# Transformer decoder layer: self-attention, cross-attention and quantised feed-forward

A Trainium2 kernel in raw Bass, and a series of changes to it. Each change is traced through the code, then its result is given.

The kernel runs a decoder layer over 8 batches, each with 8 steps over pairs of heads. `over_batches` gives every compute engine the same sequence of steps: PE does matmuls and transposes into eight PSUM banks, ACT exponentials and copies, DVE maxima, norms and subtractions, and the pool engine probability scaling and bias adds. Semaphores with running counts order all accesses across engines; no scheduler adds any. After the last batch, the tail finishes the cross-attention, quantises the normalised activations `xrT`, and runs two F16 matmul stages through `x_qT` and `h_q`. There the score, pT and other banks are used again under new names such as `h_banks` and `yT_banks`.

## The inputs

The reference program's inputs, by name, type and shape:

~~~text
x: float32 [8, 256, 128]
ctx_1024: float32 [8, 512, 128]
L0_attn_norm_scale: float32 [128]
L0_attn_wq: float32 [128, 16, 64]
L0_attn_wk: float32 [128, 16, 64]
L0_attn_wv: float32 [128, 16, 64]
L0_attn_w_out: float32 [16, 64, 128]
L0_attn_b_out: float32 [128]
L0_xattn_Wk: float32 [128, 128]
L0_xattn_Wv: float32 [128, 128]
L0_xattn_bv: float32 [128]
L0_xattn_Wq: float32 [128, 128]
L0_xattn_bq: float32 [128]
L0_xattn_Wo: float32 [128, 128]
L0_xattn_bo: float32 [128]
L0_ffn_w1: float32 [512, 128]
L0_ffn_b1: float32 [512]
L0_ffn_w2: float32 [128, 512]
L0_ffn_b2: float32 [128]
~~~

## The kernel

This version passes the check below. Parts that the changes do not touch are left out, as marked.

~~~python
from contextlib import ExitStack
import concourse.bass as bass
from concourse import mybir
F32 = mybir.dt.float32
F32R = mybir.dt.float32r
F16 = mybir.dt.float16
ALU = mybir.AluOpType
ACT = mybir.ActivationFunctionType
X_AXIS = mybir.AxisListType.X
P = 128
LN_EPS = 1e-5
RMS_EPS = 1e-6
QUANT_EPS = 1e-8
ROUND = 1.5 * 2.0**23
HALF_BASE = 1024.0
ROUND_HALF = ROUND + 0x6400
PLACE = {(0, 0): "TC", (1, 0): "TH", (1, 1): "V0", (2, 0): "V1", (2, 1): "TX", (3, 0): "QX",
         (3, 1): "SX0", (4, 0): "SX1", (4, 1): "PX0", (5, 0): "PX1", (5, 1): "UX", (6, 0): "OX",
         (6, 1): "V2", (7, 0): "V3"}
PREPARE = ["TH", "V0", "V1", "V2", "V3"]
LAST_PLACE = {k: t for k, t in PLACE.items() if t not in PREPARE}
LAST_PLACE.update({(1, 0): "R0", (1, 1): "R1", (2, 0): "R2", (6, 1): "TL"})
PLACES = {"first": {k: t for k, t in PLACE.items() if t in PREPARE}, "mid": PLACE, "last": LAST_PLACE}
TASKS = {kind: [places[k] for k in sorted(places)] for kind, places in PLACES.items()}
TASKS["start"] = PREPARE
PAIRED = ["TC", "TH", "TX", "QX", "TL"]
def decoder_layer(nc, x, ctx_in, norm_scale, wq, wk, wv, w_out, b_out, xWk, xWv, xbv, xWq, xbq,
                  xWo, xbo, w1, b1, w2, b2, out):
    B, S, D = x.shape
    H, E = wq.shape[1], wq.shape[2]
    SC = ctx_in.shape[1]
    F = w1.shape[0]
    QT = S // P
    CT = SC // P
    FT = F // P
    PAIRS = H // 2
    NT = B * QT
    assert D == P and 2 * E == P and PAIRS == 8 and QT == 2 and CT == 4 and B == 8 and FT == 4
    XSCALE = float(D) ** -0.5
    CHUNKS = NT // 4
    LAST = B - 1
    def before(kind, b, counted):
        per = {k: sum(t in counted for t in tasks) for k, tasks in TASKS.items()}
        if kind == "start":
            return 0
        if kind == "first":
            return per["start"]
# ... lines 48 to 51 left out
    def side_before(kind, b):
        return before(kind, b, [*PREPARE, *LAST_PLACE.values()])
    def side_index(kind, b, task):
        return side_before(kind, b) + TASKS[kind].index(task)
    def pair_index(kind, b, task):
        return before(kind, b, PAIRED) + [t for t in TASKS[kind] if t in PAIRED].index(task)
    def wait(eng, sem, value):
        if isinstance(value, int) and value <= 0:
            return
        eng.wait_ge(sem, value)
    with ExitStack() as ctx:
        def sb(name, shape, dt=F32):
            return ctx.enter_context(nc.sbuf_tensor(name, shape, dt))
        def bank(name):
            return ctx.enter_context(nc.psum_tensor(name, [P, 512], F32))
        def sem(name):
            return ctx.enter_context(nc.semaphore(name))
# ... lines 69 to 130 left out
        uT = sb("uT", [P, S])
        x2_all = sb("x2_all", [P, NT, D])
        xn3_all = sb("xn3_all", [P, NT, D])
        max3 = sb("max3", [P, B])
        xrT = sb("xrT", [P, NT * P])
        w1_sb = sb("w1_sb", [P, FT, D])
        w2_sb = sb("w2_sb", [P, F])
# ... lines 138 to 142 left out
        w_t = sb("w_t", [P, 2 * F])
        w1_q = sb("w1_q", [P, FT, D], F16)
        w2_q = sb("w2_q", [P, FT, P], F16)
        w1_qT = sb("w1_qT", [P, FT, P], F16)
        w2_qT = sb("w2_qT", [P, FT, D], F16)
        w_sum = sb("w_sum", [P, FT + 1])
        w_off = sb("w_off", [P, FT + 1])
        b_w = sb("b_w", [P, FT + 1])
        b_t = sb("b_t", [P, FT + 1])
        b_col = sb("b_col", [P, FT + 1])
        s1_col = sb("s1_col", [P, FT])
        h_scale = sb("h_scale", [P, FT])
        s2_col = sb("s2_col", [P, 1])
        s2_diag = sb("s2_diag", [P, P])
        fmax = sb("fmax", [P, 2])
        gmax = sb("gmax", [P, 2])
        s_act = sb("s_act", [P, 2])
        s_inv = sb("s_inv", [P, 2])
        x_qT = xrT[:].bitcast(F16).rearrange("p (t half) -> p t half", half=2)[:, :, 0]
        h_q = big[:].bitcast(F16).rearrange("p (c t half) -> p c t half", c=FT, half=2)[:, :, :, 0]
        h_max = sb("h_max", [P, FT, CHUNKS])
        h_maxs = sb("h_maxs", [P, FT, CHUNKS])
        y_sb = xn3_all[:].rearrange("p (n t) d -> p n t d", n=CHUNKS)
        score_bank = [bank("score0"), bank("score1")]
        pT_bank = [bank("pT0"), bank("pT1")]
        q_bank = bank("q_bank")
        side_bank = bank("side_bank")
        o_bank = bank("o_bank")
        acc_bank = bank("acc_bank")
        weight_banks = [*score_bank, *pT_bank]
        a_banks = [q_bank, o_bank, acc_bank, score_bank[0]]
        wq_bank = q_bank[:].bitcast(F16)
        h_banks = [*score_bank, *pT_bank]
        yT_banks = [q_bank, o_bank]
        y_banks = [side_bank, score_bank[0]]
        load_x = [sem("load_x_even"), sem("load_x_odd")]
        load_c = [sem("load_c_even"), sem("load_c_odd")]
        load_scale = sem("load_scale")
# ... lines 181 to 253 left out
        w_sum_done = sem("w_sum_done")
        w_off_done = sem("w_off_done")
        last_xT_raw = sem("last_xT_raw")
        last_xT_hi = sem("last_xT_hi")
# ... lines 258 to 263 left out
        last_px_raw = sem("last_px_raw")
        last_px_even = sem("last_px_even")
        last_px_odd = sem("last_px_odd")
        last_ux_raw = sem("last_ux_raw")
        last_ux_done = sem("last_ux_done")
        last_ox_raw = sem("last_ox_raw")
        last_x2_done = sem("last_x2_done")
        xr_raw = sem("xr_raw")
        xr_done = sem("xr_done")
        b_t_done = sem("b_t_done")
        b1_done = sem("b1_done")
        b2_done = sem("b2_done")
        s1_done = sem("s1_done")
        xq_even = sem("xq_even")
        xq_odd = sem("xq_odd")
        h_maxs_done = sem("h_maxs_done")
        h_scale_done = sem("h_scale_done")
        s2_done = sem("s2_done")
        diag_done = sem("diag_done")
        hq_act = sem("hq_act")
        hq_dve = sem("hq_dve")
        yT_raw = sem("yT_raw")
        yT_done = sem("yT_done")
        y_raw = sem("y_raw")
        def by_act(n, c):
            return c == FT - 1 or (c == FT - 2 and n % 2 == 1)
        def over_batches(eng, step):
            for j in range(PAIRS):
                step("first", 0, 0, -1, j)
            with eng.Fori(0, (B - 2) // 2) as i:
                for j in range(PAIRS):
                    step("mid", i * 2 + 1, 1, i, j)
                for j in range(PAIRS):
                    step("mid", i * 2 + 2, 0, i, j)
            for j in range(PAIRS):
                step("last", LAST, LAST % 2, (LAST - 1) // 2, j)
        def ahead(kind, j, pairs):
            return not (kind == "last" and j + pairs >= PAIRS)
        def side_at(kind, j, place):
            return PLACES[kind].get((j, place))
        block = ctx.enter_context(nc.Block())
        @block.sync
        def _(sp):
            def load_rows(b, parity):
                wait(sp, xn1_done, b - 1)
                wait(sp, xb_done, b - 1)
                sp.dma_start(x_sb[:, parity], x[bass.ds(b, 1)].rearrange("a (t p) d -> p (a t) d", p=P)
                             ).then_inc(load_x[parity], 16)
            def load_context(b, parity):
                wait(sp, ln_stats[2], b - 1)
                sp.dma_start(c_sb[:, parity], ctx_in[bass.ds(b, 1)].rearrange("a (t p) d -> p (a t) d", p=P)
                             ).then_inc(load_c[parity], 16)
# ... lines 316 to 340 left out
        def _(pe):
            def three_passes(dst, lhs_hi, lhs_lo, rhs_hi, rhs_lo):
                nc.tensor.matmul(dst, lhs_hi, rhs_hi, start=True, stop=False)
                nc.tensor.matmul(dst, lhs_hi, rhs_lo, start=False, stop=False)
                return nc.tensor.matmul(dst, lhs_lo, rhs_hi, start=False, stop=True)
            def project_q(pair, hp):
                for r in range(2):
                    a = (slice(None), pair // 4, r, pair % 4)
                    last = three_passes(q_bank[:, r * S:(r + 1) * S], a_hi[a], a_lo[a], ht_hi[:, hp], ht_lo[:, hp])
                last.then_inc(q_raw, 1)
            def scores(r, parity, hp):
                for t in range(QT):
                    q = (slice(None), parity, r, slice(t * P, (t + 1) * P))
                    last = three_passes(score_bank[r][:, t * S:(t + 1) * S], q_hi[q], q_lo[q],
                                        ht_hi[:, hp], ht_lo[:, hp])
                last.then_inc(score_raw, 1)
            def turn_probs(r, slot):
                for kt in range(QT):
                    for t in range(QT):
                        last = nc.tensor.transpose(pT_bank[r][:, kt * S + t * P:kt * S + (t + 1) * P],
                                                   prob[:, slot, t, kt * P:(kt + 1) * P], ident[:])
                last.then_inc(pT_raw, 1)
# ... lines 363 to 419 left out
            def step(kind, b, parity, i, j):
                g = b * PAIRS + j
                more_q, more_scores = ahead(kind, j, 3), ahead(kind, j, 2)
                hp = parity if j < PAIRS - 2 else 1 - parity
                if more_scores:
                    pe.wait_ge(q_lo_done, g + 3)
                if more_q:
                    project_q((j + 3) % PAIRS, parity if j < PAIRS - 3 else 1 - parity)
                if more_scores:
                    pe.wait_ge(exp_done, 2 * g + 3)
                    scores(0, j % 2, hp)
                pe.wait_ge(prob_done, 2 * g + 1)
                wait(pe, pT_done, 2 * g - 1)
                turn_probs(0, 2 * j % 8)
                if task := side_at(kind, j, 0):
                    side(kind, b, 1 - parity, i, task)
                if more_scores:
                    pe.wait_ge(exp_done, 2 * g + 4)
                    scores(1, j % 2, hp)
                pe.wait_ge(prob_done, 2 * g + 2)
                wait(pe, pT_done, 2 * g)
                turn_probs(1, 2 * j % 8 + 1)
                if not (kind == "first" and j < 1):
                    if j == 1:
                        pe.wait_ge(side_free, side_before(kind, b))
                    wait(pe, o_done, g - 1)
                    slot = 2 * (j - 1) % 4
                    values((j - 1) % PAIRS, (slot, slot + 1), 1 - parity if j == 0 else parity)
                if not (kind == "first" and j < 2):
                    if j == 2:
                        wait(pe, x1_done, b)
                    pe.wait_ge(o_done, g - 1)
                    project_out((j - 2) % PAIRS)
                if task := side_at(kind, j, 1):
                    side(kind, b, 1 - parity, i, task)
                if kind == "last" and j == 6:
                    pe.wait_ge(q_lo_done, B * PAIRS)
                    pe.wait_ge(w_q_done, 2)
                    for c in range(FT):
                        nc.tensor.transpose(wq_bank[:, c * P:(c + 1) * P], w1_q[:, c, :], ident16[:])
                    for c in range(FT):
                        last = nc.tensor.transpose(wq_bank[:, F + c * P:F + (c + 1) * P], w2_q[:, c, :], ident16[:])
                    last.then_inc(wqT_raw, 1)
# ... lines 463 to 472 left out
            for half in range(2):
                pe.wait_ge(wqT_done, half + 1)
                pe.wait_ge(wkT_done, half + 1)
                for r in range(2):
                    for k in range(4):
# ... lines 478 to 532 left out
            for t in range(QT):
# ... lines 534 to 536 left out
                last.then_inc(last_px_raw, 1)
            pe.wait_ge(xr_done, 1)
            for t, (bank_u, turned) in enumerate(((q_bank, last_px_even), (side_bank, last_px_odd))):
                pe.wait_ge(turned, 1)
                for kt in range(CT):
                    last = nc.tensor.matmul(bank_u[:, 0:P], c_sb[:, LAST % 2, kt, :], x_pT[:, kt, t, :],
                                            start=(kt == 0), stop=(kt == CT - 1))
                last.then_inc(last_ux_raw, 1)
            for t, bank_o in enumerate((o_bank, acc_bank)):
                pe.wait_ge(last_ux_done, t + 1)
                nc.tensor.matmul(bank_o[:, 0:D], uT[:, t * P:(t + 1) * P], e_sb[:], start=True, stop=True
                                 ).then_inc(last_ox_raw, 1)
            def spread_max(n, dst):
                pe.wait_ge(fmax_done, n + 1)
                nc.tensor.matmul(dst, fmax[:, n:n + 1].to_broadcast([P, P]), ident[:], start=True, stop=True
                                 ).then_inc(gmax_raw, 1)
            pe.wait_ge(xn3_done, B)
            for t in range(QT):
                last = nc.tensor.transpose(pT_bank[0][:, t * P:(t + 1) * P], xn3_all[:, NT - 2 + t, :], ident[:])
            last.then_inc(xr_raw, 1)
            spread_max(0, acc_bank[:, P:2 * P])
            pe.wait_ge(xr_done, 2)
            for n in range(CHUNKS):
                pe.wait_ge((xq_even, xq_odd)[n % 2], n // 2 + 1)
                for c in range(FT):
                    m = n * FT + c
                    wait(pe, h_done, m - 3)
                    nc.tensor.matmul(h_banks[c][:], w1_qT[:, c, :], x_qT[:, n * 512:(n + 1) * 512],
                                     start=True, stop=True).then_inc(h_raw, 1)
            spread_max(1, acc_bank[:, 2 * P:3 * P])
            pe.wait_ge(h_done, CHUNKS * FT)
            def scale_back(n):
                pe.wait_ge(yT_done, n + 1)
                wait(pe, y_done, n - 1)
                for k in range(4):
                    last = nc.tensor.matmul(y_banks[n % 2][:, k * P:(k + 1) * P],
                                            xrT[:, (4 * n + k) * P:(4 * n + k + 1) * P], s2_diag[:], start=True, stop=True)
                last.then_inc(y_raw, 1)
            for n in range(CHUNKS):
                pe.wait_ge(hq_act, (3 * n + 1) // 2 + 1)
                pe.wait_ge(hq_dve, 4 * (n + 1) - (3 * n + 1) // 2 - 1)
                wait(pe, yT_done, n - 1)
                for c in range(FT):
                    last = nc.tensor.matmul(yT_banks[n % 2][:], w2_qT[:, c, :], h_q[:, c, n * 512:(n + 1) * 512],
                                            start=(c == 0), stop=(c == FT - 1))
                last.then_inc(yT_raw, 1)
# ... lines 583 to 588 left out
        def _(act):
            def copy(dst, src, **kw):
                return nc.scalar.activation(dst, src, ACT.Copy, **kw)
            def split_hi(parity):
                return copy(q_hi[:, parity].rearrange("p r q -> p (r q)"), q_bank[:]).then_inc(q_hi_done, 1)
            def exps(r, slot):
                for t in range(QT):
                    last = nc.scalar.activation(prob[:, slot, t, :], score_bank[r][:, t * S:(t + 1) * S], ACT.Exp,
                                                bias=negmax[:, slot, t:t + 1], scale=1.0,
                                                accum_out=rowsum[:, slot, t:t + 1])
                last.then_inc(exp_done, 1)
            def side(kind, b, p, task):
# ... lines 601 to 609 left out
                if task == "TH":
                    copy(ht_hi[:, p], side_bank[:, 0:S]).then_inc(side_hi, 1)
                elif task in ("TC", "TL"):
                    copy(cT_hi[:], side_bank[:]).then_inc(side_hi, 1)
                elif task == "TX":
                    copy(x2T_hi[:], side_bank[:, 0:S]).then_inc(side_hi, 1)
                elif task == "QX":
                    nc.scalar.activation(qx_hi[:], side_bank[:, 0:S], ACT.Identity, bias=qx_bias[:]).then_inc(side_hi, 1)
                elif task[0] == "R":
                    n = int(task[1])
                    nc.scalar.activation(xrT[:, n * 512:(n + 1) * 512], side_bank[:], ACT.Relu).then_inc(side_free, 1)
                elif task[0] == "V":
                    t, half = int(task[1]) // 2, int(task[1]) % 2
                    copy(v_sb[:, p, t, half * 512:half * 512 + 512], side_bank[:]).then_inc(side_free, 1)
                elif task[:2] == "PX":
                    copy(x_pT[:, :, int(task[2]), :], side_bank[:].rearrange("p (k q) -> p k q", q=P)
                         ).then_inc(side_free, 1)
                else:
                    copy(uT[:], side_bank[:, 0:S]).then_inc(side_free, 1)
            def step(kind, b, parity, i, j):
                g = b * PAIRS + j
                more_scores = ahead(kind, j, 2)
                if ahead(kind, j, 3):
                    act.wait_ge(q_raw, g + 4)
                    split_hi((j + 3) % 2)
                if more_scores:
                    act.wait_ge(max_done, 2 * g + 5)
                    exps(0, (2 * j + 4) % 8)
                if task := side_at(kind, j, 0):
                    side(kind, b, 1 - parity, task)
                if more_scores:
                    act.wait_ge(max_done, 2 * g + 6)
                    exps(1, (2 * j + 5) % 8)
                if not (kind == "first" and j < 1):
                    act.wait_ge(o_raw, g)
                    copy(oT[:, (j - 1) % 2], o_bank[:, 0:S]).then_inc(o_done, 1)
                if task := side_at(kind, j, 1):
                    side(kind, b, 1 - parity, task)
                if kind == "last" and j == 4:
                    act.wait_ge(w_inv_done, 1)
                    for c in range(FT):
                        copy(w_t[:, c * D:(c + 1) * D], w1_sb[:, c, :], bias=ROUND, scale=w_inv[:, c:c + 1])
                    copy(w_t[:, F:2 * F], w2_sb[:], bias=ROUND, scale=w_inv[:, FT:FT + 1]).then_inc(w_t_done, 1)
                if kind == "last" and j == 7:
                    act.wait_ge(wqT_raw, 1)
                    copy(w1_qT[:].rearrange("p c f -> p (c f)"), wq_bank[:, 0:F]).then_inc(wqT8_done, 1)
                    copy(w2_qT[:].rearrange("p c f -> p (c f)"), wq_bank[:, F:2 * F]).then_inc(wqT8_done, 1)
            act.dma_start(scale_d[:], norm_scale.rearrange("(p a) -> p a", a=1)).then_inc(load_scale, 16)
            act.dma_start(wk_sb, wk.rearrange("d h e -> d (h e)")).then_inc(load_wk, 16)
# ... lines 659 to 667 left out
            act.wait_ge(load_wk, 16)
            copy(wk_sb, wk_sb, scale=scale_d[:]).then_inc(wk_scaled, 1)
            side("start", -1, 0, "TH")
            for half in range(2):
                act.wait_ge(wT_raw, 2 * half + 2)
                copy(wkT[:, 4 * half:4 * half + 4, :], weight_banks[2 * half + 1][:].rearrange("p (j d) -> p j d", d=P)
                     ).then_inc(wkT_done, 1)
            for n in range(4):
                act.wait_ge(a_raw, n + 1)
                copy(a_hi[:, n // 2, n % 2], a_banks[n][:].rearrange("p (j d) -> p j d", d=P)).then_inc(a_hi_done, 1)
            act.wait_ge(load_wv, 16)
            copy(wv_hi[:], wv_sb, scale=scale_d[:]).then_inc(wv_hi_done, 1)
            act.wait_ge(q_raw, 1)
            split_hi(0)
# ... lines 682 to 694 left out
            act.wait_ge(xw_raw, 1)
            copy(c_hi[:], pT_bank[0][:, 0:D], scale=XSCALE).then_inc(c_hi_done, 1)
            side("start", -1, 0, "V2")
            side("start", -1, 0, "V3")
            over_batches(act, step)
            act.wait_ge(o_raw, B * PAIRS)
            copy(oT[:, (PAIRS - 1) % 2], o_bank[:, 0:S]).then_inc(o_done, 1)
            act.wait_ge(xr_raw, 1)
            nc.scalar.activation(xrT[:, (NT - 4) * P:(NT - 2) * P], side_bank[:, 0:S], ACT.Relu).then_inc(xr_done, 1)
            act.wait_ge(last_xT_raw, 1)
            copy(x2T_hi[:], q_bank[:, 0:S]).then_inc(last_xT_hi, 1)
            act.wait_ge(last_qx_raw, 1)
            nc.scalar.activation(qx_hi[:], o_bank[:, 0:S], ACT.Identity, bias=qx_bias[:]).then_inc(last_qx_hi, 1)
            for t in range(QT):
                act.wait_ge(x_max_done, 2 * LAST + t + 1)
                nc.scalar.activation(x_prob[:, t, :], score_bank[t][:], ACT.Exp, bias=x_negmax[:, t:t + 1], scale=1.0,
                                     accum_out=x_rowsum[:, t:t + 1]).then_inc(last_exp_done, 1)
            act.wait_ge(last_px_raw, 2)
            copy(x_pT[:, :, 1, :], pT_bank[1][:].rearrange("p (k q) -> p k q", q=P)).then_inc(last_px_odd, 1)
            for t, bank_u in enumerate((q_bank, side_bank)):
                act.wait_ge(last_ux_raw, t + 1)
                copy(uT[:, t * P:(t + 1) * P], bank_u[:, 0:P]).then_inc(last_ux_done, 1)
            act.wait_ge(xr_raw, 2)
            nc.scalar.activation(xrT[:, (NT - 2) * P:NT * P], pT_bank[0][:, 0:S], ACT.Relu).then_inc(xr_done, 1)
            act.wait_ge(s_inv_done, 1)
            copy(xrT[:, 512:1024], xrT[:, 512:1024], bias=ROUND_HALF, scale=s_inv[:, 0:1]).then_inc(xq_odd, 1)
            act.wait_ge(b1_done, 1)
            for n in range(CHUNKS):
                for c in range(FT):
                    act.wait_ge(h_raw, n * FT + c + 1)
                    nc.scalar.activation(h_sb[:, c, n * 512:(n + 1) * 512], h_banks[c][:], ACT.Relu,
                                         bias=b_col[:, c:c + 1], scale=1.0).then_inc(h_done, 1)
            act.wait_ge(h_scale_done, 1)
            for n in range(CHUNKS):
                for c in range(FT):
                    if by_act(n, c):
                        part = h_sb[:, c, n * 512:(n + 1) * 512]
                        copy(part, part, bias=ROUND_HALF,
                             scale=h_scale[:, c:c + 1]).then_inc(hq_act, 1)
            act.wait_ge(b2_done, 1)
            for n in range(CHUNKS):
                act.wait_ge(yT_raw, n + 1)
                nc.scalar.activation(xrT[:, n * 512:(n + 1) * 512], yT_banks[n % 2][:], ACT.Identity,
                                     bias=b_col[:, FT:FT + 1], scale=1.0).then_inc(yT_done, 1)
        @block.vector
        def _(dve):
            def subtract(dst, whole, hi):
                return nc.vector.tensor_tensor(dst, whole, hi.bitcast(F32), ALU.subtract)
            def split_lo(parity):
                subtract(q_lo[:, parity].rearrange("p r q -> p (r q)"), q_bank[:],
                         q_hi[:, parity].rearrange("p r q -> p (r q)")).then_inc(q_lo_done, 1)
            def maxima(r, slot):
                nc.vector.tensor_reduce(negmax[:, slot], score_bank[r][:].rearrange("p (t k) -> p t k", k=S), X_AXIS,
                                        ALU.max, negate=True).then_inc(max_done, 1)
            def invert_sums(slot):
                nc.vector.reciprocal(rinv[:, slot], rowsum[:, slot]).then_inc(rinv_done, 1)
            def keep_turned(r, slot):
                nc.vector.tensor_copy(pT[:, slot].rearrange("p k q -> p (k q)"), pT_bank[r][:]).then_inc(pT_done, 1)
            def statistics(k, src, n):
                for t in range(QT):
                    last = nc.vector.bn_stats(stats[k][:, t, :], src[t])
                last.then_inc(ln_stats[k], 1)
                dve.wait_ge(ln_stats[k], n)
            def aggregate(k, n, mul, add):
                for t in range(QT):
                    last = nc.vector.bn_aggr(mv[k][:, t, :], stats[k][:, t, :])
                last.then_inc(ln_mv[k], 1)
                dve.wait_ge(ln_mv[k], n)
                nc.vector.tensor_scalar(veps[k][:], mv[k][:, :, 1], mul, add, ALU.mult, ALU.add).then_inc(ln_veps[k], 1)
            FIRST_NORM = (1.0 + RMS_EPS, RMS_EPS * LN_EPS)
            PLAIN_NORM = (1.0, LN_EPS)
            def normalise(k, dst, src, n, done):
                dve.wait_ge(ln_rstd[k], n)
                for t in range(QT):
                    last = nc.vector.tensor_scalar(dst[t], src[t], mv[k][:, t, 0:1], rstd[k][:, t:t + 1],
                                                   ALU.subtract, ALU.mult)
                last.then_inc(done, 1)
            def tiles(t3):
                return [t3[:, t, :] for t in range(QT)]
            def batch_tiles(rows, b):
                return [rows[:, bass.ds((b - 1) * QT + t, 1), :].rearrange("p a d -> p (a d)") for t in range(QT)]
            def x2_of(b):
                return batch_tiles(x2_all, b)
            def residual(b, p):
                wait(dve, x1b_done, b - 1)
                dve.wait_ge(acc_raw, b)
                dve.wait_ge(xb_done, b)
                nc.vector.tensor_tensor(x1_sb[:], acc_bank[:, 0:S].rearrange("p (t d) -> p t d", d=D), xb_sb[:, p],
                                        ALU.add).then_inc(x1_done, 1)
                dve.wait_ge(x1_done, b)
                statistics(1, tiles(x1_sb), b)
# ... lines 786 to 823 left out
            def weights(j):
# ... lines 825 to 830 left out
                elif j == 3:
                    dve.wait_ge(w_abs_done, 2)
                    nc.vector.tensor_scalar(w_s[:], w_abs[:], QUANT_EPS, 1.0 / 127.0, ALU.max, ALU.mult).then_inc(w_s_done, 1)
                    dve.wait_ge(w_s_done, 1)
                    nc.vector.reciprocal(w_inv[:], w_s[:]).then_inc(w_inv_done, 1)
                elif j == 5:
                    dve.wait_ge(w_t_done, 1)
                    nc.vector.tensor_scalar(w1_q[:].rearrange("p c d -> p (c d)"), w_t[:, 0:F], ROUND, None, ALU.subtract
                                            ).then_inc(w_q_done, 1)
                    nc.vector.tensor_scalar(w2_q[:], w_t[:, F:2 * F].rearrange("p (f c) -> p c f", c=FT), ROUND, None,
                                            ALU.subtract).then_inc(w_q_done, 1)
                elif j == 6:
                    dve.wait_ge(w_q_done, 2)
                    nc.vector.tensor_reduce(w_sum[:, 0:FT], w1_q[:], X_AXIS, ALU.add).then_inc(w_sum_done, 1)
                    nc.vector.tensor_reduce(w_sum[:, FT:FT + 1], w2_q[:].rearrange("p c f -> p (c f)"), X_AXIS, ALU.add
                                            ).then_inc(w_sum_done, 1)
                elif j == 7:
                    dve.wait_ge(w_sum_done, 2)
                    nc.vector.tensor_scalar(w_off[:], w_sum[:], HALF_BASE, None, ALU.mult).then_inc(w_off_done, 1)
                    nc.vector.tensor_tensor(b_w[:, 0:FT], b1_sb[:], w_inv[:, 0:FT], ALU.mult).then_inc(w_off_done, 1)
                    nc.vector.tensor_tensor(b_w[:, FT:FT + 1], b2_sb[:], w_inv[:, FT:FT + 1], ALU.mult).then_inc(w_off_done, 1)
            def step(kind, b, parity, i, j):
                g = b * PAIRS + j
                prepare, cross = kind != "last", kind != "first"
                more_scores = ahead(kind, j, 2)
                if prepare and j == 0:
                    dve.wait_ge(load_x[1 - parity], (i + 2) * 16)
                    statistics(0, tiles(x_sb[:, 1 - parity]), b + 2)
                if more_scores:
                    dve.wait_ge(score_raw, 2 * g + 5)
                    maxima(0, (2 * j + 4) % 8)
                if prepare and j == 0:
                    aggregate(0, b + 2, *FIRST_NORM)
                if ahead(kind, j, 3):
                    dve.wait_ge(q_hi_done, g + 4)
                    split_lo((j + 3) % 2)
                if cross and j == 2:
                    aggregate(1, b, *PLAIN_NORM)
                dve.wait_ge(pT_raw, 2 * g + 1)
                keep_turned(0, 2 * j % 4)
                if prepare and j == 0:
                    normalise(0, tiles(xn1), tiles(x_sb[:, 1 - parity]), b + 2, xn1_done)
                if cross and j == PAIRS - 1:
                    cross_norm(b)
                if cross and j == 2:
                    normalise(1, tiles(xn2), tiles(x1_sb), b, xn2_done)
                if task := side_at(kind, j, 0):
                    side(kind, b, 1 - parity, task)
                if cross and j == PAIRS - 2:
                    dve.wait_ge(side_free, side_index(kind, b, "OX") + 1)
                if more_scores:
                    dve.wait_ge(score_raw, 2 * g + 6)
                    maxima(1, (2 * j + 5) % 8)
                if cross and j == PAIRS - 2:
                    statistics(2, x2_of(b), b)
                if more_scores:
                    dve.wait_ge(exp_done, 2 * g + 5)
                    invert_sums((2 * j + 4) % 8)
                if cross and j == PAIRS - 2:
                    aggregate(2, b, *PLAIN_NORM)
                dve.wait_ge(pT_raw, 2 * g + 2)
                keep_turned(1, 2 * j % 4 + 1)
                if more_scores:
                    dve.wait_ge(exp_done, 2 * g + 6)
                    invert_sums((2 * j + 5) % 8)
                if cross and j == 1:
                    residual(b, 1 - parity)
                if kind == "last":
                    weights(j)
                if task := side_at(kind, j, 1):
                    side(kind, b, 1 - parity, task)
# ... lines 902 to 904 left out
            dve.wait_ge(load_scale, 16)
            nc.vector.tensor_scalar(scale_d8[:], scale_d[:], float(E) ** -0.5, None, ALU.mult).then_inc(scale8_done, 1)
            dve.wait_ge(scale8_done, 1)
            normalise(0, tiles(xn1), tiles(x_sb[:, 0]), 1, xn1_done)
            dve.wait_ge(load_wq, 16)
            nc.vector.tensor_scalar(wq_sb, wq_sb, scale_d8[:], None, ALU.mult).then_inc(wq_scaled, 1)
            side("start", -1, 0, "TH")
            for half in range(2):
                dve.wait_ge(wT_raw, 2 * half + 1)
                nc.vector.tensor_copy(wqT[:, 4 * half:4 * half + 4, :],
                                      weight_banks[2 * half][:].rearrange("p (j d) -> p j d", d=P)).then_inc(wqT_done, 1)
            for n in range(4):
                dve.wait_ge(a_hi_done, n + 1)
# ... lines 918 to 920 left out
            nc.vector.scalar_tensor_tensor(out=wv_lo[:], in0=wv_sb, scalar=scale_d[:], in1=wv_hi[:].bitcast(F32),
                                           op0=ALU.mult, op1=ALU.subtract).then_inc(wv_done, 1)
            for n in range(2):
                dve.wait_ge(q_hi_done, n + 1)
# ... lines 925 to 939 left out
            nc.vector.scalar_tensor_tensor(out=c_lo[:], in0=pT_bank[0][:, 0:D], scalar=XSCALE, in1=c_hi[:].bitcast(F32),
                                           op0=ALU.mult, op1=ALU.subtract).then_inc(xw_done, 1)
            nc.vector.tensor_scalar(qx_bias[:], pT_bank[0][:, D:D + 1], XSCALE, None, ALU.mult).then_inc(xw_done, 1)
            nc.vector.tensor_copy(xwoT[:], pT_bank[0][:, 2 * D:3 * D]).then_inc(xw_done, 1)
            dve.wait_ge(e_raw, 1)
            nc.vector.tensor_copy(e_sb[:], pT_bank[1][:, 0:D]).then_inc(e_done, 1)
            nc.vector.tensor_tensor(xout_row[:], pT_bank[1][:, D:2 * D], xbo_row[:], ALU.add).then_inc(e_done, 1)
            over_batches(dve, step)
            residual(B, LAST % 2)
# ... lines 949 to 953 left out
            nc.vector.scalar_tensor_tensor(out=qx_lo[:], in0=o_bank[:, 0:S], scalar=qx_bias[:], in1=qx_hi[:].bitcast(F32),
                                           op0=ALU.add, op1=ALU.subtract).then_inc(last_qx_lo, 1)
            for t in range(QT):
                dve.wait_ge(last_sx_raw, t + 1)
# ... lines 958 to 965 left out
            for t, bank_o in enumerate((o_bank, acc_bank)):
                dve.wait_ge(last_ox_raw, t + 1)
                nc.vector.scalar_tensor_tensor(out=x2_of(B)[t], in0=bank_o[:, 0:D], scalar=x_rinv[:, t:t + 1],
                                               in1=x1b_sb[:, t, :], op0=ALU.mult, op1=ALU.add).then_inc(last_x2_done, 1)
            dve.wait_ge(last_x2_done, 2)
            statistics(2, x2_of(B), B)
            aggregate(2, B, *PLAIN_NORM)
            cross_norm(B)
            def spread(n):
                dve.wait_ge(gmax_raw, n + 1)
                nc.vector.tensor_reduce(gmax[:, n:n + 1], acc_bank[:, (n + 1) * P:(n + 2) * P], X_AXIS, ALU.max
                                        ).then_inc(gmax_done, 1)
                dve.wait_ge(gmax_done, n + 1)
                nc.vector.tensor_scalar(s_act[:, n:n + 1], gmax[:, n:n + 1], QUANT_EPS, 1.0 / 255.0, ALU.max, ALU.mult
                                        ).then_inc(s_act_done, 1)
                dve.wait_ge(s_act_done, n + 1)
                nc.vector.reciprocal(s_inv[:, n:n + 1], s_act[:, n:n + 1]).then_inc(s_inv_done, 1)
                dve.wait_ge(s_inv_done, n + 1)
            def bias_columns(n, cols, done):
                nc.vector.tensor_scalar(b_t[:, cols], b_w[:, cols], s_inv[:, n:n + 1], ROUND, ALU.mult, ALU.add
                                        ).then_inc(b_t_done, 1)
                dve.wait_ge(b_t_done, n + 1)
                nc.vector.scalar_tensor_tensor(out=b_col[:, cols], in0=b_t[:, cols], scalar=ROUND, in1=w_off[:, cols],
                                               op0=ALU.subtract, op1=ALU.subtract).then_inc(done, 1)
            dve.wait_ge(max3_done, B)
            nc.vector.tensor_reduce(fmax[:, 0:1], max3[:], X_AXIS, ALU.max).then_inc(fmax_done, 1)
            spread(0)
            def quantise_x(n):
                nc.vector.tensor_scalar(xrT[:, n * 512:(n + 1) * 512], xrT[:, n * 512:(n + 1) * 512], s_inv[:, 0:1],
                                        ROUND_HALF, ALU.mult, ALU.add).then_inc((xq_even, xq_odd)[n % 2], 1)
            quantise_x(0)
            dve.wait_ge(w_off_done, 3)
            bias_columns(0, slice(0, FT), b1_done)
            quantise_x(2)
            dve.wait_ge(xr_done, 2)
            wait(dve, xq_odd, 1)
            quantise_x(3)
            nc.vector.tensor_scalar(s1_col[:], w_s[:, 0:FT], s_act[:, 0:1], None, ALU.mult).then_inc(s1_done, 1)
            for n in range(CHUNKS):
                for c in range(FT):
                    dve.wait_ge(h_done, n * FT + c + 1)
                    nc.vector.tensor_reduce(h_max[:, c, n:n + 1], h_sb[:, c, n * 512:(n + 1) * 512], X_AXIS, ALU.max
                                            ).then_inc(h_max_done, 1)
            dve.wait_ge(h_max_done, CHUNKS * FT)
            dve.wait_ge(s1_done, 1)
            nc.vector.tensor_tensor(h_maxs[:], h_max[:], s1_col[:].unsqueeze(2).to_broadcast([P, FT, CHUNKS]), ALU.mult
                                    ).then_inc(h_maxs_done, 1)
            dve.wait_ge(h_maxs_done, 1)
            nc.vector.tensor_reduce(fmax[:, 1:2], h_maxs[:].rearrange("p c n -> p (c n)"), X_AXIS, ALU.max
                                    ).then_inc(fmax_done, 1)
            spread(1)
            nc.vector.tensor_scalar(h_scale[:], s1_col[:], s_inv[:, 1:2], None, ALU.mult).then_inc(h_scale_done, 1)
            nc.vector.tensor_scalar(s2_col[:], w_s[:, FT:FT + 1], s_act[:, 1:2], None, ALU.mult).then_inc(s2_done, 1)
            dve.wait_ge(h_scale_done, 1)
            for n in range(CHUNKS):
                for c in range(FT):
                    if not by_act(n, c):
                        part = h_sb[:, c, n * 512:(n + 1) * 512]
                        nc.vector.tensor_scalar(part, part, h_scale[:, c:c + 1], ROUND_HALF, ALU.mult, ALU.add
                                                ).then_inc(hq_dve, 1)
                if n == 0:
                    bias_columns(1, slice(FT, FT + 1), b2_done)
                    dve.wait_ge(s2_done, 1)
                    nc.vector.tensor_scalar(s2_diag[:], ident[:], s2_col[:], None, ALU.mult).then_inc(diag_done, 1)
            for n in range(CHUNKS):
                dve.wait_ge(y_raw, n + 1)
                nc.vector.tensor_tensor(y_sb[:, n], y_banks[n % 2][:].rearrange("p (t d) -> p t d", d=D),
                                        x2_all[:, 4 * n:4 * n + 4, :], ALU.add).then_inc(y_done, 1)
        @block.gpsimd
        def _(pool):
            def inverse_root(k, n):
                pool.wait_ge(ln_veps[k], n)
                nc.gpsimd.tensor_tensor(rstd[k][:], veps[k][:], ln_pow[:], ALU.pow).then_inc(ln_rstd[k], 1)
            def add_bias(p):
                nc.gpsimd.tensor_tensor(xb_sb[:, p], x_sb[:, p], bout_row[:].unsqueeze(1).to_broadcast([P, QT, D]),
                                        ALU.add).then_inc(xb_done, 1)
            def scale_probs(slot):
                nc.gpsimd.tensor_tensor(prob[:, slot], prob[:, slot], rinv[:, slot].unsqueeze(2).to_broadcast([P, QT, S]),
                                        ALU.mult).then_inc(prob_done, 1)
            def cross_bias(b):
                pool.wait_ge(x1_done, b)
                wait(pool, ln_stats[2], b - 1)
                nc.gpsimd.tensor_tensor(x1b_sb[:], x1_sb[:], xout_row[:].unsqueeze(1).to_broadcast([P, QT, D]),
                                        ALU.add).then_inc(x1b_done, 1)
            def step(kind, b, parity, i, j):
                g = b * PAIRS + j
                prepare, cross = kind != "last", kind != "first"
                more_scores = ahead(kind, j, 2)
                if cross and j == 2:
                    inverse_root(1, b)
                if prepare and j == 0:
                    inverse_root(0, b + 2)
                if cross and j == PAIRS - 1:
                    inverse_root(2, b)
                if more_scores:
                    pool.wait_ge(rinv_done, 2 * g + 5)
                    scale_probs((2 * j + 4) % 8)
                if prepare and j == 1:
                    wait(pool, x1_done, b)
                    add_bias(1 - parity)
                if cross and j == 3:
                    cross_bias(b)
                if more_scores:
                    pool.wait_ge(rinv_done, 2 * g + 6)
                    scale_probs((2 * j + 5) % 8)
# ... lines 1071 to 1089 left out
_INS = ['x', 'ctx_1024', 'L0_attn_norm_scale', 'L0_attn_wq', 'L0_attn_wk', 'L0_attn_wv', 'L0_attn_w_out',
        'L0_attn_b_out', 'L0_xattn_Wk', 'L0_xattn_Wv', 'L0_xattn_bv', 'L0_xattn_Wq', 'L0_xattn_bq', 'L0_xattn_Wo',
        'L0_xattn_bo', 'L0_ffn_w1', 'L0_ffn_b1', 'L0_ffn_w2', 'L0_ffn_b2']
def kernel(**inputs):
# ... lines 1094 to 1099 left out
    for name in _INS:
        a = _np.ascontiguousarray(inputs[name])
        arrays[f"in_{name}_dram"] = a
        args.append(nc.dram_tensor(f"in_{name}_dram", a.shape, _mybir.dt.from_np(a.dtype), kind="ExternalInput").ap())
    out = nc.dram_tensor("out_0_dram", inputs["x"].shape, _mybir.dt.float32, kind="ExternalOutput").ap()
# ... lines 1105 to 1108 left out
~~~

## The check

Each version is built for the chip and then run in the instruction-level simulator with its race detector on. The run must end, and the outputs must be finite and agree with the reference within bounds. A version can fail by a data race (a PSUM bank conflict among them), a semaphore race, a deadlock, NaN or inf, wrong values, a read of memory that it has not written, or a refusal by the build. The simulator fills memory that was never written with NaN and refuses most reads of bytes that still belong to an earlier tile.

## Change 1, to the kernel above

~~~diff
--- before.py
+++ after.py
@@ -12,8 +12,7 @@
 RMS_EPS = 1e-6
 QUANT_EPS = 1e-8
 ROUND = 1.5 * 2.0**23
-HALF_BASE = 1024.0
-ROUND_HALF = ROUND + 0x6400
+UNIT_ULP = 1024.0
 PLACE = {(0, 0): "TC", (1, 0): "TH", (1, 1): "V0", (2, 0): "V1", (2, 1): "TX", (3, 0): "QX",
          (3, 1): "SX0", (4, 0): "SX1", (4, 1): "PX0", (5, 0): "PX1", (5, 1): "UX", (6, 0): "OX",
          (6, 1): "V2", (7, 0): "V3"}
@@ -158,10 +157,10 @@
         gmax = sb("gmax", [P, 2])
         s_act = sb("s_act", [P, 2])
         s_inv = sb("s_inv", [P, 2])
-        x_qT = xrT[:].bitcast(F16).rearrange("p (t half) -> p t half", half=2)[:, :, 0]
-        h_q = big[:].bitcast(F16).rearrange("p (c t half) -> p c t half", c=FT, half=2)[:, :, :, 0]
+        x_qT = sb("x_qT", [P, NT * P], F16)
         h_max = sb("h_max", [P, FT, CHUNKS])
         h_maxs = sb("h_maxs", [P, FT, CHUNKS])
+        h_q = v_sb[:].rearrange("p a t e -> p (a t e)").bitcast(F16).rearrange("p (c t) -> p c t", c=FT)
         y_sb = xn3_all[:].rearrange("p (n t) d -> p n t d", n=CHUNKS)
         score_bank = [bank("score0"), bank("score1")]
         pT_bank = [bank("pT0"), bank("pT1")]
@@ -555,7 +554,6 @@
                 last = nc.tensor.transpose(pT_bank[0][:, t * P:(t + 1) * P], xn3_all[:, NT - 2 + t, :], ident[:])
             last.then_inc(xr_raw, 1)
             spread_max(0, acc_bank[:, P:2 * P])
-            pe.wait_ge(xr_done, 2)
             for n in range(CHUNKS):
                 pe.wait_ge((xq_even, xq_odd)[n % 2], n // 2 + 1)
                 for c in range(FT):
@@ -717,7 +715,7 @@
             act.wait_ge(xr_raw, 2)
             nc.scalar.activation(xrT[:, (NT - 2) * P:NT * P], pT_bank[0][:, 0:S], ACT.Relu).then_inc(xr_done, 1)
             act.wait_ge(s_inv_done, 1)
-            copy(xrT[:, 512:1024], xrT[:, 512:1024], bias=ROUND_HALF, scale=s_inv[:, 0:1]).then_inc(xq_odd, 1)
+            copy(x_qT[:, 512:1024], xrT[:, 512:1024], bias=UNIT_ULP, scale=s_inv[:, 0:1]).then_inc(xq_odd, 1)
             act.wait_ge(b1_done, 1)
             for n in range(CHUNKS):
                 for c in range(FT):
@@ -728,8 +726,7 @@
             for n in range(CHUNKS):
                 for c in range(FT):
                     if by_act(n, c):
-                        part = h_sb[:, c, n * 512:(n + 1) * 512]
-                        copy(part, part, bias=ROUND_HALF,
+                        copy(h_q[:, c, n * 512:(n + 1) * 512], h_sb[:, c, n * 512:(n + 1) * 512], bias=UNIT_ULP,
                              scale=h_scale[:, c:c + 1]).then_inc(hq_act, 1)
             act.wait_ge(b2_done, 1)
             for n in range(CHUNKS):
@@ -846,7 +843,7 @@
                                             ).then_inc(w_sum_done, 1)
                 elif j == 7:
                     dve.wait_ge(w_sum_done, 2)
-                    nc.vector.tensor_scalar(w_off[:], w_sum[:], HALF_BASE, None, ALU.mult).then_inc(w_off_done, 1)
+                    nc.vector.tensor_scalar(w_off[:], w_sum[:], UNIT_ULP, None, ALU.mult).then_inc(w_off_done, 1)
                     nc.vector.tensor_tensor(b_w[:, 0:FT], b1_sb[:], w_inv[:, 0:FT], ALU.mult).then_inc(w_off_done, 1)
                     nc.vector.tensor_tensor(b_w[:, FT:FT + 1], b2_sb[:], w_inv[:, FT:FT + 1], ALU.mult).then_inc(w_off_done, 1)
             def step(kind, b, parity, i, j):
@@ -991,8 +988,8 @@
             nc.vector.tensor_reduce(fmax[:, 0:1], max3[:], X_AXIS, ALU.max).then_inc(fmax_done, 1)
             spread(0)
             def quantise_x(n):
-                nc.vector.tensor_scalar(xrT[:, n * 512:(n + 1) * 512], xrT[:, n * 512:(n + 1) * 512], s_inv[:, 0:1],
-                                        ROUND_HALF, ALU.mult, ALU.add).then_inc((xq_even, xq_odd)[n % 2], 1)
+                nc.vector.tensor_scalar(x_qT[:, n * 512:(n + 1) * 512], xrT[:, n * 512:(n + 1) * 512], s_inv[:, 0:1],
+                                        UNIT_ULP, ALU.mult, ALU.add).then_inc((xq_even, xq_odd)[n % 2], 1)
             quantise_x(0)
             dve.wait_ge(w_off_done, 3)
             bias_columns(0, slice(0, FT), b1_done)
@@ -1020,9 +1017,8 @@
             for n in range(CHUNKS):
                 for c in range(FT):
                     if not by_act(n, c):
-                        part = h_sb[:, c, n * 512:(n + 1) * 512]
-                        nc.vector.tensor_scalar(part, part, h_scale[:, c:c + 1], ROUND_HALF, ALU.mult, ALU.add
-                                                ).then_inc(hq_dve, 1)
+                        nc.vector.tensor_scalar(h_q[:, c, n * 512:(n + 1) * 512], h_sb[:, c, n * 512:(n + 1) * 512],
+                                                h_scale[:, c:c + 1], UNIT_ULP, ALU.mult, ALU.add).then_inc(hq_dve, 1)
                 if n == 0:
                     bias_columns(1, slice(FT, FT + 1), b2_done)
                     dve.wait_ge(s2_done, 1)
~~~

The quantised activations go as F16 with bias `UNIT_ULP` into a new `x_qT` and an `h_q` laid over `v_sb`, and PE's `xr_done` wait before the `h_banks` matmuls goes. Two things are to be checked: whether every `values` read of `v_sb` ends before `h_q` is written, and whether ACT's Relu read of `pT_bank[0]` ends before PE's matmul into that bank.

`h_q` is written by ACT and DVE. ACT first waits for `h_raw` up to 16, and DVE for `h_done` up to 16, which ACT raises behind those `h_raw` waits. The matmuls that raise `h_raw` follow the pair loop and its `values` calls in PE's code. The Trainium skill's TensorE page has matmuls start and complete in program order, so those reads of `v_sb` are over. The last pair's `values` call comes after the loop, and ACT's `act.wait_ge(o_raw, B * PAIRS)` covers it ahead of the `h_raw` waits.

ACT's Relu reads `pT_bank[0][:, 0:S]` after `act.wait_ge(xr_raw, 2)` and then raises `xr_done` to 2. `h_banks[2]` is `pT_bank[0]`, so PE writes that bank at n = 0, c = 2. Between raising `xr_raw` to 2 and that matmul, PE waits only for `fmax_done` at 1 and `xq_even` at 1, both from DVE; `wait(pe, h_done, m - 3)` has value -1 and emits nothing.

DVE raises `xq_even` in `quantise_x(0)`, ahead of its own `dve.wait_ge(xr_done, 2)`. PE's earlier waits on `last_ux_done` cover ACT copies that precede the Relu. The read and the write are unordered in one bank and the same quadrants, a collision by the skill's PSUM page.

Verdict: it fails with a data race.

Result: the version failed with a data race.

~~~text
PsumBankConflict: PSUM bank conflict (core 0): PE WRITE(pT0) and the earlier Activation READ(pT0) both use PSUM bank 2, partitions 0-31, and nothing orders them: the earlier instruction is Activation instruction #520 and engine PE is only synchronized with Activation instructions through #519. Two engines may not access one 2048-byte PSUM bank within the same 32-partition quadrant at the same time, reads included and whether or not their bytes overlap (here partitions 0-127 on Activation and 0-127 on PE): the bank is one single-ported RAM per partition and the hardware does not arbitrate. On trn2 the NEFF runs to completion and NRT reports TRAINIUM_NC_ERROR_TYPE_PSUM_COLLISION (NRT_EXEC_COMPLETED_WITH_ERR, code 1004), a colliding read can return corrupted data and a colliding Activation or DVE write is mostly dropped; measured for every pairing of a PE write, an Activation read or write and a DVE read or write in one block, clean across quadrants and across banks. Order the two with a semaphore wait, or put them on different banks. (neuron-cc's scheduler fences such pairs, in a pass concourse does not run; Tile serializes the accesses to each PSUM bank.)
[cut]
~~~

## Change 2, to the kernel above

~~~diff
--- before.py
+++ after.py
@@ -12,8 +12,7 @@
 RMS_EPS = 1e-6
 QUANT_EPS = 1e-8
 ROUND = 1.5 * 2.0**23
-HALF_BASE = 1024.0
-ROUND_HALF = ROUND + 0x6400
+UNIT_ULP = 1024.0
 PLACE = {(0, 0): "TC", (1, 0): "TH", (1, 1): "V0", (2, 0): "V1", (2, 1): "TX", (3, 0): "QX",
          (3, 1): "SX0", (4, 0): "SX1", (4, 1): "PX0", (5, 0): "PX1", (5, 1): "UX", (6, 0): "OX",
          (6, 1): "V2", (7, 0): "V3"}
@@ -158,10 +157,10 @@
         gmax = sb("gmax", [P, 2])
         s_act = sb("s_act", [P, 2])
         s_inv = sb("s_inv", [P, 2])
-        x_qT = xrT[:].bitcast(F16).rearrange("p (t half) -> p t half", half=2)[:, :, 0]
-        h_q = big[:].bitcast(F16).rearrange("p (c t half) -> p c t half", c=FT, half=2)[:, :, :, 0]
+        x_qT = sb("x_qT", [P, NT * P], F16)
         h_max = sb("h_max", [P, FT, CHUNKS])
         h_maxs = sb("h_maxs", [P, FT, CHUNKS])
+        h_q = v_sb[:].rearrange("p a t e -> p (a t e)").bitcast(F16).rearrange("p (c t) -> p c t", c=FT)
         y_sb = xn3_all[:].rearrange("p (n t) d -> p n t d", n=CHUNKS)
         score_bank = [bank("score0"), bank("score1")]
         pT_bank = [bank("pT0"), bank("pT1")]
@@ -276,6 +275,7 @@
         s1_done = sem("s1_done")
         xq_even = sem("xq_even")
         xq_odd = sem("xq_odd")
+        h_pool_done = sem("h_pool_done")
         h_maxs_done = sem("h_maxs_done")
         h_scale_done = sem("h_scale_done")
         s2_done = sem("s2_done")
@@ -717,7 +717,7 @@
             act.wait_ge(xr_raw, 2)
             nc.scalar.activation(xrT[:, (NT - 2) * P:NT * P], pT_bank[0][:, 0:S], ACT.Relu).then_inc(xr_done, 1)
             act.wait_ge(s_inv_done, 1)
-            copy(xrT[:, 512:1024], xrT[:, 512:1024], bias=ROUND_HALF, scale=s_inv[:, 0:1]).then_inc(xq_odd, 1)
+            copy(x_qT[:, 512:1024], xrT[:, 512:1024], bias=UNIT_ULP, scale=s_inv[:, 0:1]).then_inc(xq_odd, 1)
             act.wait_ge(b1_done, 1)
             for n in range(CHUNKS):
                 for c in range(FT):
@@ -728,8 +728,7 @@
             for n in range(CHUNKS):
                 for c in range(FT):
                     if by_act(n, c):
-                        part = h_sb[:, c, n * 512:(n + 1) * 512]
-                        copy(part, part, bias=ROUND_HALF,
+                        copy(h_q[:, c, n * 512:(n + 1) * 512], h_sb[:, c, n * 512:(n + 1) * 512], bias=UNIT_ULP,
                              scale=h_scale[:, c:c + 1]).then_inc(hq_act, 1)
             act.wait_ge(b2_done, 1)
             for n in range(CHUNKS):
@@ -846,7 +845,7 @@
                                             ).then_inc(w_sum_done, 1)
                 elif j == 7:
                     dve.wait_ge(w_sum_done, 2)
-                    nc.vector.tensor_scalar(w_off[:], w_sum[:], HALF_BASE, None, ALU.mult).then_inc(w_off_done, 1)
+                    nc.vector.tensor_scalar(w_off[:], w_sum[:], UNIT_ULP, None, ALU.mult).then_inc(w_off_done, 1)
                     nc.vector.tensor_tensor(b_w[:, 0:FT], b1_sb[:], w_inv[:, 0:FT], ALU.mult).then_inc(w_off_done, 1)
                     nc.vector.tensor_tensor(b_w[:, FT:FT + 1], b2_sb[:], w_inv[:, FT:FT + 1], ALU.mult).then_inc(w_off_done, 1)
             def step(kind, b, parity, i, j):
@@ -991,8 +990,8 @@
             nc.vector.tensor_reduce(fmax[:, 0:1], max3[:], X_AXIS, ALU.max).then_inc(fmax_done, 1)
             spread(0)
             def quantise_x(n):
-                nc.vector.tensor_scalar(xrT[:, n * 512:(n + 1) * 512], xrT[:, n * 512:(n + 1) * 512], s_inv[:, 0:1],
-                                        ROUND_HALF, ALU.mult, ALU.add).then_inc((xq_even, xq_odd)[n % 2], 1)
+                nc.vector.tensor_scalar(x_qT[:, n * 512:(n + 1) * 512], xrT[:, n * 512:(n + 1) * 512], s_inv[:, 0:1],
+                                        UNIT_ULP, ALU.mult, ALU.add).then_inc((xq_even, xq_odd)[n % 2], 1)
             quantise_x(0)
             dve.wait_ge(w_off_done, 3)
             bias_columns(0, slice(0, FT), b1_done)
@@ -1020,9 +1019,8 @@
             for n in range(CHUNKS):
                 for c in range(FT):
                     if not by_act(n, c):
-                        part = h_sb[:, c, n * 512:(n + 1) * 512]
-                        nc.vector.tensor_scalar(part, part, h_scale[:, c:c + 1], ROUND_HALF, ALU.mult, ALU.add
-                                                ).then_inc(hq_dve, 1)
+                        nc.vector.tensor_scalar(h_q[:, c, n * 512:(n + 1) * 512], h_sb[:, c, n * 512:(n + 1) * 512],
+                                                h_scale[:, c:c + 1], UNIT_ULP, ALU.mult, ALU.add).then_inc(hq_dve, 1)
                 if n == 0:
                     bias_columns(1, slice(FT, FT + 1), b2_done)
                     dve.wait_ge(s2_done, 1)
~~~

The quantised activations are written as F16 with bias `UNIT_ULP` into a new buffer `x_qT` and an `h_q` laid over `v_sb`, and a semaphore `h_pool_done` is declared. Two things are to be checked: whether every `values` read of `v_sb` ends before `h_q` is written, and whether the F16 write rounds to the integer plus the offset that `w_off` removes.

`h_q` is written by six ACT copies and ten DVE instructions. ACT reaches them after waiting for `h_raw` up to 16, and DVE after `h_done` up to 16, which ACT raises behind those `h_raw` waits. The matmuls that raise `h_raw` follow the pair loop and its `values` calls in PE's code. The Trainium skill's TensorE page has matmuls start and complete in program order, so those reads of `v_sb` have ended. The last pair's `values` call comes after the loop, and ACT's `act.wait_ge(o_raw, B * PAIRS)` covers it ahead of the `h_raw` waits. PE reads `h_q` behind `hq_act` at 1, 3, 4, 6 and `hq_dve` at 3, 5, 8, 10, the running totals under `by_act`.

Relu leaves the activations non-negative, and `s_inv` inverts the maximum times 1/255, so scaled values lie in 0 to 255 and the sum with `UNIT_ULP` in 1024 to 1279. F16 numbers from 1024 to 2048 are spaced by 1, so the write stores an integer plus 1024. A matmul then carries an extra 1024 times the weight sum. `w_off` is `w_sum` times `UNIT_ULP`, and `bias_columns` subtracts exactly that.

Verdict: it passes the check.

Result: the version passed the check.

## Change 3, on top of change 2

~~~diff
--- before.py
+++ after.py
@@ -157,10 +157,10 @@
         gmax = sb("gmax", [P, 2])
         s_act = sb("s_act", [P, 2])
         s_inv = sb("s_inv", [P, 2])
-        x_qT = sb("x_qT", [P, NT * P], F16)
+        x_qT = xrT[:].bitcast(F16).rearrange("p (t half) -> p t half", half=2)[:, :, 0]
+        h_q = big[:].bitcast(F16).rearrange("p (c t half) -> p c t half", c=FT, half=2)[:, :, :, 0]
         h_max = sb("h_max", [P, FT, CHUNKS])
         h_maxs = sb("h_maxs", [P, FT, CHUNKS])
-        h_q = v_sb[:].rearrange("p a t e -> p (a t e)").bitcast(F16).rearrange("p (c t) -> p c t", c=FT)
         y_sb = xn3_all[:].rearrange("p (n t) d -> p n t d", n=CHUNKS)
         score_bank = [bank("score0"), bank("score1")]
         pT_bank = [bank("pT0"), bank("pT1")]
@@ -275,7 +275,6 @@
         s1_done = sem("s1_done")
         xq_even = sem("xq_even")
         xq_odd = sem("xq_odd")
-        h_pool_done = sem("h_pool_done")
         h_maxs_done = sem("h_maxs_done")
         h_scale_done = sem("h_scale_done")
         s2_done = sem("s2_done")
~~~

`x_qT` and `h_q` become strided F16 views of `xrT` and `big` again, still written directly as F16, and `h_pool_done` is removed. Two things are to be checked: whether each F16 write into `x_qT` or `h_q` lands only on a word whose F32 value has already been read, and whether PE's matmuls read exactly the halves that were written.

`x_qT` element t is the first half of word t of `xrT`. `quantise_x` and ACT's copy use one slice for source and destination, so element t reads word t and writes into word t alone; in any element order, no write meets an unread word. `h_q` is the same view of `big`. In the kernel above `part` of `h_sb` is written and PE reads it back as `h_q`, so both address the same words. The other reads of `h_sb`, the 16 `h_max` reductions, end at `dve.wait_ge(h_max_done, CHUNKS * FT)`, before `h_scale_done` rises, for which both writers wait.

PE's matmuls slice `x_qT` and `h_q` as the writers do, skipping the stale second halves. Chunks 0 to 3 wait for `xq_even` 1, `xq_odd` 1, `xq_even` 2 and `xq_odd` 2; `wait(dve, xq_odd, 1)` puts ACT's increment first. The `h_q` reads wait for `hq_act` at 1, 3, 4, 6 and `hq_dve` at 3, 5, 8, 10, the totals under `by_act`. ACT's Identity waits for `yT_raw`, which PE raises after all its `x_qT` matmuls, and rewrites whole words of `xrT` before `scale_back` reads them.

Verdict: it passes the check.

Result: the version passed the check.
